# A change to a kernel

A Trainium2 kernel in raw Bass. Each change is traced through the code before it is run; then its result is given, and at the end why.

## The inputs

The reference program's inputs, by name, type and shape:

~~~text
L0_attn_x: float32 [8, 512, 256]
L0_attn_log_A_real: float32 [256, 64]
L0_attn_A_imag: float32 [256, 64]
L0_attn_C_re: float32 [256, 64]
L0_attn_C_im: float32 [256, 64]
L0_attn_log_dt: float32 [256]
L0_attn_D: float32 [256]
L0_attn_ln_w: float32 [256]
L0_attn_ln_b: float32 [256]
L0_ffn_ln_g: float32 [256]
L0_ffn_ln_b: float32 [256]
L0_ffn_rW: float32 [256, 8]
L0_ffn_rb: float32 [8]
L0_ffn_W1: float32 [8, 256, 512]
L0_ffn_b1: float32 [8, 512]
L0_ffn_W2: float32 [8, 512, 256]
L0_ffn_b2: float32 [8, 256]
~~~

## The kernel

This version passes the check below. Parts that the changes do not touch are left out, as marked.

~~~python
import concourse.bass as bass
from concourse import mybir
from concourse.alu_op_type import AluOpType as ALU
F32 = mybir.dt.float32
F32R = mybir.dt.float32r
BF16 = mybir.dt.bfloat16
I32 = mybir.dt.int32
U32 = mybir.dt.uint32
ACT = mybir.ActivationFunctionType
AX = mybir.AxisListType
P = 128
B, T, H, N = 8, 512, 256, 64
E, F = 8, 512
EPS = 1e-5
KT = T // P
# ... lines 16 to 18 left out
REGION = B * T + P
LAG = 3
TILES = 2 * B * T // P + E - 1
ROWS = E * REGION
# ... lines 23 to 29 stand in the diff
class Seq:
    def __init__(self, eng, sem):
        self.eng, self.sem, self.n = eng, sem, 0
# ... lines 33 to 37 left out
TAB = E * E + 2 * (TILES + 1)
def program(nc, x, fwd_tab, inv_tab, lag_tab, swap_in, phase_in, ident_in, upper_in, tile_tab, lar, aim, cre, cim,
            ldt, d_skip, ln_w, ln_b, ffn_g, ffn_b, r_w, r_b, w1, b1, w2, b2, out, dbg=None):
    sems = {}
    def sem(name):
        if name not in sems:
            sems[name] = nc.alloc_semaphore(name)
        return sems[name]
    def at(name, shape, dt, off):
        return nc.alloc_sbuf_tensor_at(name, shape, dt, offset=BASE + off)
    o0 = 128 * KB + 64
# ... lines 49 to 53 left out
    xs = [at(f"xs{b}", [P, 4, H], F32, k * KB) for b, k in enumerate((80, 84, 88, 92, 96, 100, 112, 116))]
    kf = at("kf", [P, 2, KT, H], F32, 104 * KB)
    zn = [at(f"zn{i}", [P, 4, W], F32, 120 * KB + 4 * i * 4 * W) for i in range(2)]
    zn += [at(f"zn{i}", [P, 4, W], F32, o0 + 4 * (i - 2) * 4 * W) for i in (2, 3)]
# ... lines 58 to 60 left out
    ft = at("ft", [P, 2, 2, T], F32, o0 + 12 * KB)
# ... lines 62 to 70 left out
    zt = at("zt", [P, 2, T], F32, o0 + 66 * KB)
# ... lines 72 to 84 left out
    ident = at("ident", [P, P], F32, c0)
# ... lines 86 to 90 left out
    st = at("st", [P, 4, 4, 6], F32, c0 + 5568)
    mv = [at(f"mv{i}", [P, 4, 2], F32, c0 + 1664 + 32 * i) for i in range(4)]
    sd = at("sd", [P, 4, 4], F32, c0 + 1792)
    eps = at("eps", [P, 2], F32, c0 + 1856)
# ... lines 95 to 101 left out
    xb = at("xb", [P, B, 4], F32, c0 + 2176)
    mi = at("mi", [P, 4, 8], U32, c0 + 2304)
# ... lines 104 to 111 left out
    pos = [at(f"pos{i}", [P, 2, 4], U32, c0 + 3296 + 32 * i) for i in range(2)]
# ... lines 113 to 115 left out
    mv1 = at("mv1", [P, B, 4, 2], F32, c0 + 3680)
    mx_all = at("mx_all", [P, B, 4, E], F32, c0 + 3936)
    tab = at("tab", [1, 2, TILES + 1], I32, c0 + 4960)
    d_rep = at("d_rep", [P, H], F32, o0 + 72 * KB)
# ... lines 120 to 125 stand in the diff
    x1m = at("x1m", [P, B, 4, H], F32, 112 * KB + 64)
    b2r = at("b2r", [P, E, H], F32, o0 + 16 * KB)
    z_in = [at(f"z_in{i}", [P, W], F32, o0 + 24 * KB + 1056 * i) for i in range(2)]
    z_f = at("z_f", [P, 2, P], F32, o0 + 27 * KB)
    b1r = at("b1r", [P, E, F], F32, o0 + 28 * KB)
    y_sb = [at(f"y_sb{i}", [P, H], F32, o0 + (44 + i) * KB) for i in range(2)]
# ... lines 132 to 135 left out
    m0 = o0 + 48 * KB
    cnt = at("cnt", [P, 8, E], F32, m0)
    tri = at("tri", [P, E, E], F32, m0 + 256)
    padi = at("padi", [1, E], I32, m0 + 512)
    padf = at("padf", [1, E], F32, m0 + 544)
    rm = at("rm", [P, 2, 4, 4], F32, m0 + 576)
# ... lines 142 to 155 stand in the diff
        return psum[:, 512 * n:512 * (n + w)]
    fw = [[bank(2 * i + c).rearrange("p (k h) -> p k h", k=2) for c in range(2)] for i in range(2)]
    iv = [bank(4 + c) for c in range(2)]
    tp = [bank(6), bank(7)]
    tp_last = {B - 2: [bank(2), bank(3)], B - 1: [bank(0), bank(1)]}
    ps_z = [bank(7 * i)[:, 0:256].rearrange("p (k t) -> p k t", k=2) for i in range(2)]
    ps_h = [bank(1 + i) for i in range(2)]
    ps_t = [bank(3 + i).rearrange("p (k t) -> p k t", k=4) for i in range(2)]
    ps_y = [bank(5 + i)[:, 0:H] for i in range(2)]
    k_wide = [bank(4 * (1 - ht), 4) for ht in range(2)]
    k_out = [bank(4 * (1 - ht), 4).rearrange("p (g c) -> p g c", g=P // GROUP) for ht in range(2)]
    def wide_bank(n):
        return bank(2 + n % 6).rearrange("p (s h) -> p s h", s=2)
# ... lines 169 to 172 left out
        return (0, 3) if odd else (1, 2)
    def kf_bank(odd, g):
        return bank(4 + 2 * odd, 2)[:, g * H:(g + 1) * H]
# ... lines 176 to 182 stand in the diff
    def hn(a):
        return a.rearrange("(t p) n -> p t n", p=P)
    def steps(step):
        for n in range(-1, B + LAG):
            step(n)
    def gate(eng):
        eng.sem_inc(sem(f"gate_{eng.engine.name}"), 1)
    class Row:
        def __init__(self, n, k):
            self.b, self.live, self.par = n + k, 0 <= n + k < B, (n + k) % 2
# ... lines 193 to 195 left out
    def tiles(eng, part):
        loaded[eng.engine.name] = {}
        for i in range(-2, 3):
            part(i, i % 2, i)
        with eng.Fori(0, (TILES - 5) // UNROLL) as j:
            loaded[eng.engine.name] = {}
            for u in range(UNROLL):
                part(j * UNROLL + (3 + u), (1 + u) % 2, u)
        loaded[eng.engine.name] = {}
        for i in range(TILES - 2, TILES + 1):
            part(i, i % 2, i)
    def load_expert(eng, e):
        eng.dma_start(w_raw[e][:, 0:1024].rearrange("p (k f) -> p k f", k=2),
                      w1[e].rearrange("(k p) f -> p k f", p=P)).then_inc(sem(f"in_w{e}"), 16)
        eng.dma_start(w_raw[e][:, 1024:2048].rearrange("p (k f) -> p k f", k=4),
# ... lines 211 to 217 stand in the diff
        return b % 2 if b < 6 else b - 4
    def live(t):
        return not isinstance(t, int) or 0 <= t < TILES
    def expert(eng, t, u):
        if u not in loaded[eng.engine.name]:
            loaded[eng.engine.name][u] = eng.value_load(tab[0:1, 1, bass.ds(t, 1)], min_val=0, max_val=E - 1)
        return loaded[eng.engine.name][u]
    def early(t, n=1):
        return isinstance(t, int) and t < n
    with nc.Block() as block:
        @block.sync
        def _(sp):
# ... lines 230 to 233 left out
            sp.dma_start(ident[:, :], ident_in).then_inc(sem("in_modes"), 16)
# ... lines 235 to 249 left out
            for b in range(4):
                sp.dma_start(xs[b][:, :, :], x[:, b]).then_inc(sem(f"in_x{b}"), 16)
            sp.dma_start(lag[:, :, :, :], lag_tab).then_inc(sem("in_lag"), 16)
            sp.wait_ge(sem("k_qf"), 4)
            for b in range(4, B):
                sp.dma_start(xs[b][:, :, :], x[:, b]).then_inc(sem(f"in_x{b}"), 16)
            sp.dma_start(ft[:, :, :, :], fwd_tab).then_inc(sem("in_tab"), 16)
            sp.dma_start(it[:, :, :, :], inv_tab).then_inc(sem("in_tab"), 16)
            sp.wait_ge(sem("k_mm"), 2)
            for e in range(3):
# ... lines 260 to 277 stand in the diff
            sp.wait_ge(sem("inv_mm"), B)
            for e in range(E):
# ... lines 280 to 288 stand in the diff
                sp.wait_ge(sem(f"scattered{par}"), 64 * 6)
            load_expert(sp, 7)
            sp.wait_ge(sem("pad_set"), 1)
# ... lines 292 to 297 stand in the diff
                    sp.wait_ge(sem("tz_mm"), t - 1)
                    sp.wait_ge(sem("dest_ready"), t - 1)
                sp.dma_start(z_in[par][:, :], z_rows[bass.ds(row, P), :]).then_inc(sem(f"z_in{par}"), 16)
            sp.wait_ge(sem("tab_ready"), 1)
            sp.wait_ge(sem("pads"), 16 * E)
            for i in (2, 3):
                sp.wait_ge(sem(f"scattered{i}"), 128)
# ... lines 305 to 328 stand in the diff
            sp.wait_ge(sem("stored"), 16 * B)
        @block.scalar
        def _(act):
            seq = Seq(act, sem("act_seq"))
            def sigma(row, slot):
# ... lines 334 to 336 left out
                nc.scalar.activation(sd[:, slot, :], mv1[:, row.b, :, 1] if slot == 3 else mv[slot][:, :, 1], ACT.Sqrt, bias=eps[:, slot // 3:slot // 3 + 1],
                                     scale=(1.0, 1.0 / H, 1.0, (1.0 + EPS) / H)[slot]).then_inc(sem(f"sd{slot}"), 1)
            def spread(g):
                bs = slice(*SPREADS[g])
                act.wait_ge(sem("var0"), bs.stop)
                nc.scalar.activation(sdx[:, bs], mvx[:, bs, :, 1], ACT.Sqrt, bias=eps[:, 0:1]).then_inc(sem("sd0"), 1)
            def normalise(b, g):
# ... lines 344 to 346 left out
                for k in range(4):
                    last = nc.scalar.activation(xn[b % 3][:, k], xs[b][:, k], ACT.Identity, bias=rsx[:, b, 4 + k:5 + k],
                                                scale=rsx[:, b, k:k + 1])
# ... lines 350 to 360 left out
            nc.scalar.activation(sm[:, 0], quant[:, 1, :, 0, :], ACT.Tanh, scale=0.5).then_inc(sem("k_tanh"), 1)
            act.wait_ge(sem("k_tr"), 1)
            nc.scalar.copy(qt[:, :, :], bank(0).rearrange("p (q h) -> p q h", q=2)).then_inc(sem("k_qt"), 1)
            act.wait_ge(sem("k_qt"), 1)
            act.wait_ge(sem("k_ang"), 1)
            nc.scalar.activation(ang[:, :, :, :], ang[:, :, :, :], ACT.Sin, scale=TURN).then_inc(sem("k_trig"), 1)
            for i in range(QH):
                last = nc.scalar.activation(tq[:, i], qt[:, 0], ACT.Identity, bias=phase[:, 0:1], scale=PN * (i + 0.5))
# ... lines 369 to 372 left out
            nc.scalar.activation(turn_p[:, :, :], vp[:, PH:PN], ACT.Identity, bias=rnd[:, 0:1]).then_inc(sem("k_kp"), 1)
            for u in range(2):
                act.wait_ge(sem("k_yq"), u + 1)
                nc.scalar.activation(turn_q[:, 8 * u:8 * u + 8], tq[:, 8 * u:8 * u + 8], ACT.Identity,
                                     bias=rnd[:, 0:1]).then_inc(sem("k_kq"), 1)
            act.wait_ge(sem("k_fp"), 1)
            nc.scalar.activation(turn_p[:, :, :], vp[:, PH:PN], ACT.Sin, scale=-TURN).then_inc(sem("k_sin_p"), 1)
            for u in range(2):
                act.wait_ge(sem("k_fq"), u + 1)
                qs = slice(8 * u, 8 * u + 8)
                nc.scalar.activation(tq[:, qs], tq[:, qs], ACT.Sin, scale=-TURN).then_inc(sem("k_sin_q"), 1)
            def fine_half(u):
                for i in range(16 * u, 16 * u + 16):
                    last = nc.scalar.activation(mag_q[:, i], qt[:, 1], ACT.Exp, scale=float(PN * coarse(i)))
# ... lines 387 to 389 left out
            for i in range(PN):
                last = nc.scalar.activation(mag_p[:, i], qt[:, 1], ACT.Exp, scale=float(fine(i)))
# ... lines 392 to 400 left out
            def renormalise(row):
                act.wait_ge(sem("x1_mean"), row.b + 1)
                for k in range(4):
                    last = nc.scalar.activation(dump[:, k], xs[row.b][:, k], ACT.Square, bias=mv1[:, row.b, k, 0:1],
                                                accum_out=mv1[:, row.b, k, 1:2])
                last.then_inc(sem("var3"), 1)
                sigma(row, 3)
                act.wait_ge(sem("st_x1"), row.b + 1)
                if row.b < 2:
# ... lines 410 to 415 stand in the diff
                for k in range(4):
                    last = nc.scalar.activation(zn[buf(row.b)][:, k, 0:H], xs[row.b][:, k],
                                                ACT.Identity, bias=rs[:, 3, 4 + k:5 + k], scale=rs[:, 3, k:k + 1])
                last.then_inc(sem("zn_ready"), 1)
# ... lines 420 to 422 left out
            def step(n):
                inv, cur, tail = (Row(n, k) for k in (0, -1, -2))
                if cur.live:
                    sigma(cur, 2)
                    act.wait_ge(sem("st_r"), cur.b + 1)
                    for k in range(4):
                        last = nc.scalar.activation(r[:, k], r[:, k], ACT.Identity, bias=rs[:, 2, 4 + k:5 + k],
                                                    scale=rs[:, 2, k:k + 1])
                    last.then_inc(sem("r_norm"), 1)
                if tail.live:
# ... lines 433 to 435 left out
                    for k in range(2):
                        nc.scalar.activation(zt[:, k, :], route(tail.b)[k], ACT.Identity, bias=gb[:, 1, k:k + 1],
                                             scale=gb[:, 0, k:k + 1]).then_inc(sem("zt_ready"), 1)
                for e in HIGH.get(n, ()):
                    split_high(e)
                if cur.live:
                    act.wait_ge(sem("o_mean"), cur.b + 1)
                    for k in range(4):
                        last = nc.scalar.activation(dump[:, k], o[:, k], ACT.Square, bias=mv[1][:, k, 0:1],
# ... lines 445 to 447 left out
                if inv.live:
# ... lines 449 to 452 left out
                if cur.live:
# ... lines 454 to 458 left out
            spread(2)
            for b in range(4, B):
                normalise(b, 2)
# ... lines 462 to 468 stand in the diff
            def part(i, par, u):
                t, q = i + 2, par
                if live(t):
                    act.wait_ge(sem("tz_mm"), t + 1)
                    if not early(t):
                        act.wait_ge(sem("z_split"), t)
                    for k in range(2):
                        last = nc.scalar.activation(z_f[:, k], ps_z[q][:, k], ACT.Identity, bias=gb[:, 1, k:k + 1],
                                                    scale=gb[:, 0, k:k + 1])
                    last.then_inc(sem("zf_ready"), 1)
                t, q = i, par
                if live(t):
                    act.wait_ge(sem("th_mm"), t + 1)
                    if not early(t, 2):
                        act.wait_ge(sem("l2_mm"), t - 1)
                    nc.scalar.copy(h_hl[q][:, 0], ps_t[q]).then_inc(sem("h_high"), 1)
                t, q = i + 1, 1 - par
                if live(t):
                    act.wait_ge(sem("hb_ready"), t + 1)
# ... lines 488 to 528 stand in the diff
            V = nc.vector
            def do(ins, fill=iter(())):
                seq.inc(ins)
                for other in fill:
                    other()
                    break
                seq.wait()
            def stats(src, slot):
                for k in range(4):
                    last = V.bn_stats(st[:, slot, k, :], src(k))
                do(last)
                for k in range(4):
                    last = V.bn_aggr(mv[slot][:, k, :], st[:, slot, k, :])
                last.then_inc(sem(f"var{slot}"), 1)
            def statistics(b):
# ... lines 544 to 546 left out
                for k in range(4):
                    last = V.bn_stats(st[:, b % 4, k, :], xs[b][:, k])
                do(last)
                for k in range(4):
                    last = V.bn_aggr(mvx[:, b, k, :], st[:, b % 4, k, :])
                last.then_inc(sem("var0"), 1)
            def scales(g):
                dve.wait_ge(sem("sd0"), g + 1)
                bs = slice(*SPREADS[g])
                do(V.reciprocal(rsx[:, bs, 0:4], sdx[:, bs]))
# ... lines 557 to 564 left out
            V.memset(eps[:, 0:1], EPS)
            V.memset(eps[:, 1:2], EPS * EPS)
# ... lines 567 to 572 left out
            def twice(a):
                return a.unsqueeze(1).to_broadcast([P, 2, N])
            def pair(a):
                return a.unsqueeze(1).to_broadcast([P, 2, 2, N])
# ... lines 577 to 715 left out
            def place(row):
# ... lines 717 to 726 left out
                with nc.allow_low_precision(reason="one term of each sum is not zero, and it is a whole number"):
                    V.tensor_reduce(pos[row.par][:, :, :], prod[:, :, :, :], AX.X, ALU.add).then_inc(sem("pos_ready"), 1)
            def step(n):
# ... lines 730 to 747 left out
                if cur.live:
# ... lines 749 to 755 left out
                    V.tensor_scalar(mv[1][:, :, 0], st[:, 1, 0, 0:4], -1.0 / H, None, ALU.mult).then_inc(sem("o_mean"), 1)
# ... lines 757 to 760 left out
                if cur.live:
                    do(inverse(cur, 1))
                    V.tensor_tensor(xb[:, cur.b], mv[1][:, :, 0], rs[:, 1, 0:4], ALU.mult).then_inc(sem("st_o"), 1)
                    for k in range(4):
                        last = V.scalar_tensor_tensor(xs[cur.b][:, k], o[:, k], rs[:, 1, k:k + 1], xs[cur.b][:, k], ALU.mult,
                                                      ALU.add, accum_out=st[:, 3, 0, k:k + 1])
                    last.then_inc(sem("x1_ready"), 1)
                    dve.wait_ge(sem("x1_ready"), cur.b + 1)
                    V.tensor_scalar(mv1[:, cur.b, :, 0], st[:, 3, 0, 0:4], -1.0 / H, None, ALU.mult).then_inc(sem("x1_mean"), 1)
                for e in LOW.get(n, ()):
                    split_low(e)
                if tail.live and n != B:
                    choose(tail)
                if cur.live:
                    do(inverse(cur, 3))
                    V.tensor_tensor(rs[:, 3, 4:8], mv1[:, cur.b, :, 0], rs[:, 3, 0:4], ALU.mult).then_inc(sem("st_x1"), 1)
# ... lines 777 to 790 left out
            dve.wait_ge(sem("zn_ready"), B)
            dve.wait_ge(sem("cnt_mm"), 1)
            do(V.tensor_copy(cnt[:, 0], tp[1][:, 0:E]))
            V.memset(zpad[:, 0:H], 0.0)
            V.memset(zpad[:, H + 1:W], -1.0)
            V.tensor_scalar(zpad[:, H:H + 1], tok[:, 0, 0:1], 1.0 / (4 * B), float(TRASH), ALU.mult, ALU.add)
# ... lines 797 to 802 left out
            do(V.tensor_tensor(tri[:, :, :], tri[:, :, :], cnt[:, 1].unsqueeze(1).to_broadcast([P, E, E]), ALU.mult))
            do(V.tensor_reduce(cnt[:, 2], tri[:, :, :], AX.X, ALU.add))
            NT = TILES + 1
            do(V.tensor_tensor(cmp_t[:, :, :], cnt[:, 2].unsqueeze(1).to_broadcast([P, NT, E]),
                               iot[:, 0].unsqueeze(2).to_broadcast([P, NT, E]), ALU.is_le))
            do(V.tensor_tensor(cmp_n[:, :, :], cmp_t[:, :, :], cnt[:, 1].unsqueeze(1).to_broadcast([P, NT, E]), ALU.mult))
            V.tensor_reduce(tf[:, 0], cmp_t[:, :, :], AX.X, ALU.add)
            do(V.tensor_reduce(tf[:, 1], cmp_n[:, :, :], AX.X, ALU.add))
# ... lines 811 to 813 left out
            do(V.scalar_tensor_tensor(tf[0:1, 0], tf[0:1, 1], -float(P), tf[0:1, 2], ALU.mult, ALU.add))
            V.tensor_scalar(tab[:, 0], tf[0:1, 0], padf[:, E - 1:E], None, ALU.min).then_inc(sem("tab_ready"), 1)
            for e in LOW[B + LAG]:
# ... lines 817 to 843 stand in the diff
                    V.tensor_tensor(dest[:, bass.ds(t, 1)], z_in[q][:, H:H + 1], flag[:, :],
                                    ALU.add).then_inc(sem("dest_ready"), 1)
                    dve.wait_ge(sem("zf_ready"), t + 1)
                    if not early(t, 2):
                        dve.wait_ge(sem("l1_mm"), t - 1)
                    V.tensor_copy(z_hl[q][:, 0], z_f[:, :, :]).then_inc(sem("z_high"), 1)
                    dve.wait_ge(sem("z_high"), t + 1)
                    V.tensor_tensor(z_hl[q][:, 1], z_f[:, :, :], z_hl[q][:, 0].bitcast(F32),
                                    ALU.subtract).then_inc(sem("z_split"), 1)
                t, q = i + 1, 1 - par
                if live(t):
                    e = expert(dve, t, u + 1)
                    dve.wait_ge(sem("l1_mm"), t + 1)
                    if not early(t):
                        dve.wait_ge(sem("hg_ready"), t)
                    V.tensor_tensor(hb[:, :], ps_h[q], b1r[:, bass.ds(e, 1)].rearrange("p a f -> p (a f)"),
                                    ALU.add).then_inc(sem("hb_ready"), 1)
                t, q = i, par
                if live(t):
                    dve.wait_ge(sem("h_high"), t + 1)
                    V.tensor_tensor(h_hl[q][:, 1], ps_t[q], h_hl[q][:, 0].bitcast(F32),
                                    ALU.subtract).then_inc(sem("h_split"), 1)
                t, q = i - 1, 1 - par
                if live(t):
# ... lines 868 to 925 stand in the diff
            def combine(row, u):
                n, par = row.b * 2 + u, row.par
                pool.wait_ge(sem("mult_done"), n + 1)
                ks = slice(2 * u, 2 * u + 2)
                G.tensor_tensor(yf[par][:, 0, ks], yf[par][:, 0, ks], tmp[u][:, 0],
                                ALU.subtract).then_inc(sem("yf_ready"), 1)
                G.tensor_tensor(yf[par][:, 1, ks], yf[par][:, 1, ks], tmp[u][:, 1],
                                ALU.add).then_inc(sem("yf_ready"), 1)
            def fold(b):
                pool.wait_ge(sem("xn_ready"), b + 1)
                G.tensor_tensor(pm[b][:, 0], xn[b % 3][:, 0:2], xn[b % 3][:, 2:4], ALU.add).then_inc(sem("pm_ready"), 1)
                G.tensor_tensor(pm[b][:, 1], xn[b % 3][:, 0:2], xn[b % 3][:, 2:4], ALU.subtract).then_inc(sem("pm_ready"), 1)
            def scatter(row, lo, hi):
                pool.wait_ge(sem("pos_ready"), row.b + 1)
                for i in range(lo, hi):
                    pool.indirect_dma_start(z_rows, bass.IndirectOffsetOnAxis(ap=pos[row.par][:, i // 4, i % 4:i % 4 + 1], axis=0),
                                            zn[buf(row.b)][:, i % 4], None).then_inc(sem(f"scattered{buf(row.b)}"), 16)
            def step(n):
                nxt, cur, tail, last_tail = (Row(n, k) for k in (1, 0, -2, -LAG))
                if cur.live and cur.b:
# ... lines 946 to 948 left out
                if last_tail.live and n != B + 1:
                    scatter(last_tail, 0, 5)
                if nxt.live:
# ... lines 952 to 956 left out
                if last_tail.live and n != B + 1:
# ... lines 958 to 960 left out
                for b in FOLDS.get(n, ()):
                    fold(b)
# ... lines 963 to 992 stand in the diff
            for q in range(4):
                if q % 2 == 0:
                    pe.wait_ge(sem("k_quant" if q else "k_ua"), 1)
                for ht in range(2):
                    last = TE.transpose(bank(0, 2)[:, q * H + ht * P:q * H + ht * P + P],
                                        quant[:, q, ht].rearrange("p d n -> p (d n)"), ident[:, :])
# ... lines 999 to 1001 left out
            for n in range(PN // 2):
# ... lines 1003 to 1006 left out
                TE.matmul(wide_bank(n), swap[:, 0] if plus else ident[:, :], by_re[:, 2 * u:2 * u + 2], start=True, stop=False)
                TE.matmul(wide_bank(n), swap[:, 1 + plus], by_im[:, 2 * u:2 * u + 2], start=False,
                          stop=True).then_inc(sem("k_w"), 1)
            pe.wait_ge(sem("k_pf"), PN // 2)
            for ht in range(2):
                pe.wait_ge(sem("k_qf"), 3 + ht)
                for g in range(P // GROUP):
                    hs = slice(ht * P + g * GROUP, ht * P + (g + 1) * GROUP)
                    n = 1 if g % 8 == 7 else 2
                    last = TE.matmul(k_wide[ht][:, 64 * g:64 * (g + n)].rearrange("p (n s j) -> p n s j", n=n, j=GROUP),
                                     vq[:, hs, :].rearrange("p j q -> p (j q)"),
                                     vp[:, :, hs].unsqueeze(1).to_broadcast([P, n, PN, GROUP]), start=True, stop=True)
                last.then_inc(sem("k_mm"), 1)
            def fwd(row, u):
# ... lines 1021 to 1024 left out
                for c in range(2):
                    for k in range(2):
                        kt = 2 * u + k
                        for t in range(2):
                            last = TE.matmul(fw[u][c][:, k], ft[:, c, t, kt * P:(kt + 1) * P], pm[row.b][:, c, t],
# ... lines 1030 to 1032 left out
            for ht in range(2):
                pe.wait_ge(sem("kt_dve"), ht + 1)
                pe.wait_ge(sem("kt_act"), ht + 1)
                for odd in range(2):
                    for g in range(4):
                        for l in range(2):
                            last = TE.matmul(kf_bank(odd, g)[:, ht * P:ht * P + P], lag[:, of_parity(odd)[l], g, :],
# ... lines 1040 to 1058 left out
            def turn(row):
                pe.wait_ge(sem("zn_ready"), row.b + 1)
# ... lines 1061 to 1067 left out
            def step(n):
# ... lines 1069 to 1100 left out
                if cur.live:
# ... lines 1102 to 1105 left out
            TE.matmul(tp[1][:, 0:E], upper[:, 1, :], carry_b[:, :], start=True, stop=True).then_inc(sem("cnt_mm"), 1)
            def part(i, par, u):
                e1 = expert(pe, i + 1, u + 1) if live(i + 1) else 0
                e2 = expert(pe, i - 1, u - 1) if live(i - 1) else 0
                t, q = i + 2, par
                if live(t):
                    pe.wait_ge(sem(f"z_in{q}"), (t - q) * 8 + 16)
                    if not early(t, 2):
                        pe.wait_ge(sem("zf_ready"), t - 1)
                    for k in range(2):
                        last = TE.transpose(ps_z[q][:, k], z_in[q][:, k * P:(k + 1) * P], ident[:, :])
                    last.then_inc(sem("tz_mm"), 1)
                t, q = i + 1, 1 - par
                if live(t):
                    if early(t):
                        pe.wait_ge(sem("w_low"), E)
                    pe.wait_ge(sem("z_split"), t + 1)
                    if not early(t, 2):
                        pe.wait_ge(sem("hb_ready"), t - 1)
                    n = 0
                    for k in range(2):
                        for a, c in ((0, 0), (0, 1), (1, 0)):
                            last = TE.matmul(ps_h[q], z_hl[q][:, a, k], w_at(e1, c, k * F, F), start=n == 0, stop=n == 5)
                            n += 1
                    last.then_inc(sem("l1_mm"), 1)
                t, q = i, par
                if live(t):
                    pe.wait_ge(sem("hg_ready"), t + 1)
                    if not early(t, 2):
                        pe.wait_ge(sem("h_split"), t - 1)
                    for k in range(4):
                        last = TE.transpose(ps_t[q][:, k], hg[q][:, k * P:(k + 1) * P], ident[:, :])
                    last.then_inc(sem("th_mm"), 1)
                t, q = i - 1, 1 - par
                if live(t):
                    pe.wait_ge(sem("h_split"), t + 1)
                    if not early(t, 2):
                        pe.wait_ge(sem("y_ready"), t - 1)
                    n = 0
                    for k in range(4):
                        for a, c in ((0, 0), (0, 1), (1, 0)):
                            last = TE.matmul(ps_y[q], h_hl[q][:, a, k], w_at(e2, c, 1024 + k * H, H), start=n == 0, stop=n == 11)
                            n += 1
# ... lines 1149 to 1172 stand in the diff
    return QH - 1 - i if i < QH else i
def lag_of(tile, to, q):
    return PN * coarse(q) + fine(tile // 2 * PH + 2 * to + tile % 2)
# ... lines 1176 to 1180 left out
def consts():
    import numpy as np
    t = np.arange(T // 2)
    k = np.concatenate([np.arange(T // 2), T - 1 - np.arange(T // 2)])
    ang = np.pi / 2048 * (((2 * k[None, :] + 1) * (2 * t[:, None] - 511)) % 4096)
    f = np.stack([np.cos(ang), -np.sin(ang)])
    fwd = f.reshape(2, 2, P, T).transpose(2, 0, 1, 3)
    inv = (f / T).transpose(0, 2, 1).reshape(2, KT, P, T // 2).transpose(2, 0, 1, 3)
    l = np.arange(T)
    rows = np.array([lag_of(i // P, i // QN % 4, i % QN) for i in range(T)])
    a2 = np.pi / 1024 * (((2 * k[None, :T // 2] + 1) * l[:, None]) % 2048)
# ... lines 1192 to 1197 left out
    nt = TILES + 1
# ... lines 1199 to 1203 left out
def kernel(**inputs):
# ... lines 1205 to 1208 left out
    half = [x[:, :T // 2], x[:, :T // 2 - 1:-1]]
# ... lines 1210 to 1214 left out
    for i, a in enumerate(arrays):
        name = f"in_{i}_dram"
        given[name] = np.ascontiguousarray(a)
        args.append(nc.dram_tensor(name, given[name].shape, mybir.dt.from_np(given[name].dtype), kind="ExternalInput").ap())
    out = nc.dram_tensor("out_dram", (P, B, 4, H), F32, kind="ExternalOutput").ap()
# ... lines 1220 to 1223 left out
~~~

## The check

Each version is built for the chip and then run in the instruction-level simulator with its race detector on. The run must end, and the outputs must be finite and agree with the reference within bounds. A version can fail by a data race, a semaphore race, a deadlock, NaN or inf, wrong values, a read of memory that it has not written, or a refusal by the build. The simulator fills memory that was never written with NaN and refuses most reads of bytes that still belong to an earlier tile.

## Change 1, to the kernel above

~~~diff
--- before.py
+++ after.py
@@ -23,7 +23,7 @@
 ROUND = 12582912.0
 TURN = 6.283185
 W = H + 2
-TRASH = 2 * B * T
+TRASH = B * T
 UNROLL = 6
 KB = 1024
 BASE = 16512
@@ -120,6 +120,10 @@
     tab_e = at("tab_e", [P, TILES + 1], F32, c0 + 5952)
     dest = at("dest", [P, TILES + 1], U32, c0 + 6240)
     dst = [at(f"dst{i}", [P, 1], U32, c0 + 6528 + 32 * i) for i in range(2)]
+    row_of = at("row_of", [P, TILES + 1], U32, o0 + 71 * KB + 256)
+    widx = [at(f"widx{i}", [P, 1], U32, o0 + 71 * KB + 32 * i) for i in range(2)]
+    wt = [at(f"wt{i}", [P, 1], F32, o0 + 71 * KB + 64 + 32 * i) for i in range(2)]
+    yw = [at(f"yw{i}", [P, H], F32, o0 + (69 + i) * KB) for i in range(2)]
     flag = at("flag", [P, 1], F32, c0 + 6592)
     ws = at("ws", [P, E, 2, 2048], F32R, 0)
     w_raw = [at(f"w_raw{e}", [P, 2048], F32, (16 * e + 8) * KB) for e in range(E)]
@@ -142,14 +146,13 @@
     mvm = [at(f"mvm{i}", [P, 4, 2], F32, m0 + 704 + 32 * i) for i in range(2)]
     wsm = at("wsm", [P, B, 4, E], F32, m0 + KB)
     wgt = at("wgt", [P, 4, B, 4], F32, m0 + 2 * KB)
-    rsm = at("rsm", [P, 4, B, 4], F32, m0 + 2 * KB + 512)
+    rsm = at("rsm", [P, 2, B, 4], F32, m0 + 2 * KB + 512)
     zpad = at("zpad", [P, W], F32, m0 + 3 * KB)
     cmp_t = at("cmp_t", [P, TILES + 1, E], F32, o0 + 57 * KB)
     cmp_n = at("cmp_n", [P, TILES + 1, E], F32, o0 + 60 * KB)
     tf = at("tf", [P, 3, TILES + 1], F32, o0 + 63 * KB)
     iot = at("iot", [P, 2, TILES + 1], F32, o0 + 65 * KB)
-    ya = at("ya", [P, B, 2, 4, H], F32, 0)
-    diag = [at(f"diag{i}", [P, 2, 4, P], F32, o0 + (28 + 4 * i) * KB) for i in range(2)]
+    yr = at("yr", [P, B, 4, H], F32, 0)
     acc = at("acc", [P, B, 4, H], F32, 64 * KB)
     psum = nc.alloc_psum_tensor("psum", [P, 8 * 512], F32)
     def bank(n, w=1):
@@ -176,7 +179,8 @@
     def w_at(e, c, at_, n):
         return ws[:, bass.ds(e, 1), c, at_:at_ + n].rearrange("p a n -> p (a n)")
     z_rows = nc.dram_tensor("z_rows", [ROWS, W], F32, kind="Internal").ap()
-    y_rows = nc.dram_tensor("y_rows", [TRASH + P, H], F32, kind="Internal").ap()
+    y_rows = nc.dram_tensor("y_rows", [B * T + P, H], F32, kind="Internal").ap()
+    w_rows = nc.dram_tensor("w_rows", [2 * B * T, 1], F32, kind="Internal").ap()
     x1_dram = nc.dram_tensor("x1_dram", [P, B, 4, H], F32, kind="Internal").ap()
     def rep(a, parts=P):
         return bass.AP(a.tensor, a.offset, [[0, parts]] + [list(q) for q in a.ap])
@@ -211,7 +215,7 @@
                       w2[e].rearrange("(k p) f -> p k f", p=P)).then_inc(sem(f"in_w{e}"), 16)
     def back(n):
         return n * -1 + (B - 1)
-    ps_mix = [bank(2 * i, 2) for i in range(2)]
+    y_tok = y_rows[0:TRASH, :].rearrange("(p b k) h -> p b k h", b=B, k=4)
     def route(b):
         return tp_last.get(b, tp)
     def buf(b):
@@ -260,18 +264,20 @@
                 load_expert(sp, e)
             sp.wait_ge(sem("fwd_mm"), 8)
             load_expert(sp, 3)
+            def store_rows(lo, hi):
+                for b in range(lo, hi):
+                    sp.wait_ge(sem("x1_ready"), b + 1)
+                    sp.dma_start(x1_dram[:, b], xs[b][:, :, :]).then_inc(sem("x1_stored"), 16)
+                    sp.wait_ge(sem("zn_ready"), b + 1)
+                    sp.dma_start(y_tok[:, b], zn[buf(b)][:, :, 0:H]).then_inc(sem(f"zn_stored{buf(b)}"), 16)
+                sp.wait_ge(sem("x1_stored"), 16 * hi)
+            store_rows(0, 4)
+            load_expert(sp, 5)
+            store_rows(4, 5)
             sp.wait_ge(sem("kf_mm"), 2)
             sp.wait_ge(sem("fwd_mm"), 16)
             load_expert(sp, 4)
-            def store_x1(lo, hi):
-                for b in range(lo, hi):
-                    sp.wait_ge(sem("x1_ready"), b + 1)
-                    sp.dma_start(x1_dram[:, b], xs[b][:, :, :]).then_inc(sem("x1_stored"), 16)
-                sp.wait_ge(sem("x1_stored"), 16 * hi)
-            store_x1(0, 4)
-            sp.wait_ge(sem("zn_ready"), 4)
-            load_expert(sp, 5)
-            store_x1(4, 6)
+            store_rows(5, 6)
             sp.wait_ge(sem("zn_ready"), 6)
             sp.wait_ge(sem("mult_done"), 2 * B)
             load_expert(sp, 6)
@@ -280,9 +286,7 @@
                 sp.dma_start(b1r[:, e], rep(b1[e])).then_inc(sem("in_b"), 16)
             for e in range(E):
                 sp.dma_start(b2r[:, e], rep(b2[e])).then_inc(sem("in_b"), 16)
-            store_x1(6, 8)
-            sp.wait_ge(sem("zn_ready"), B)
-            sp.wait_ge(sem("x1_ready"), B)
+            store_rows(6, 8)
             sp.dma_start(tri[:, :, :], tile_tab[:, 0:E * E].rearrange("p (a b) -> p a b", a=E)).then_inc(sem("in_e"), 16)
             sp.dma_start(iot[:, :, :], tile_tab[:, E * E:TAB].rearrange("p (a b) -> p a b", a=2)).then_inc(sem("in_e"), 16)
             for par in range(2):
@@ -292,6 +296,7 @@
             behind = [sp.value_load(padi[0:1, e:e + 1], min_val=0, max_val=ROWS - P) for e in range(E)]
             for e in range(E):
                 sp.dma_start(z_rows[bass.ds(behind[e], P), :], zpad[:, :]).then_inc(sem("pads"), 16)
+            sp.dma_start(y_rows[TRASH:TRASH + P, :], zpad[:, 0:H]).then_inc(sem("trash_set"), 16)
             def load_z(t, par):
                 row = sp.value_load(tab[0:1, 0, bass.ds(t, 1)], min_val=0, max_val=ROWS - P)
                 if not (isinstance(t, int) and t < 2):
@@ -305,24 +310,21 @@
             load_z(0, 0)
             load_z(1, 1)
             sp.dma_start(x1m[:, 4:8], x1_dram[:, 4:8]).then_inc(sem("x1_in"), 16)
+            sp.wait_ge(sem("wgt_ready"), 1)
+            sp.dma_start(w_rows.rearrange("(c p n) o -> p c (n o)", c=2, p=P),
+                         wgt[:, 0:2].rearrange("p c b k -> p c (b k)")).then_inc(sem("w_stored"), 16)
             with sp.Fori(0, (TILES - 3) // 2) as j:
                 load_z(j * 2 + 2, 0)
                 load_z(j * 2 + 3, 1)
             load_z(TILES - 1, 0)
             sp.wait_ge(sem("l2_mm"), TILES)
-            sp.wait_ge(sem("x1_in"), 16)
             sp.wait_ge(sem("y_out0"), 16 * ((TILES + 1) // 2))
             sp.wait_ge(sem("y_out1"), 16 * (TILES // 2))
-            y_tok = y_rows[0:TRASH, :].rearrange("(c p b k) h -> p b c (k h)", c=2, b=B, k=4)
             for n in range(B):
-                if n >= 2:
-                    sp.wait_ge(sem(f"y0_in{n % 2}"), 16 * (n // 2))
-                    sp.wait_ge(sem(f"y1_in{n % 2}"), 16 * (n // 2))
-                if n == 3:
+                if n == 2:
+                    sp.wait_ge(sem("x1_in"), 16)
                     sp.dma_start(x1m[:, 0:4], x1_dram[:, 0:4]).then_inc(sem("x1_in"), 16)
-                for c in (1, 0):
-                    sp.dma_start(ya[:, n, c], y_tok[:, B - 1 - n, c].rearrange("p (k h) -> p k h", k=4)).then_inc(
-                        sem(f"y{c}_in{n % 2}"), 16)
+                sp.dma_start(yr[:, n], y_tok[:, B - 1 - n]).then_inc(sem(f"y_in{n}"), 16)
             for n in range(B):
                 sp.wait_ge(sem("m_out"), n + 1)
                 sp.dma_start(out[:, B - 1 - n], acc[:, n]).then_inc(sem("stored"), 16)
@@ -410,6 +412,7 @@
                     act.wait_ge(sem("pm_ready"), 2 * B)
                 elif row.b < 6:
                     act.wait_ge(sem(f"scattered{row.par}"), 64 * (row.b - row.par))
+                    act.wait_ge(sem(f"zn_stored{row.par}"), 8 * (row.b - row.par))
                 elif row.b == 6:
                     act.wait_ge(sem("fwd_mm"), 2 * B)
                 nc.scalar.copy(zn[buf(row.b)][:, :, H], tok[:, row.b])
@@ -462,7 +465,6 @@
             steps(step)
             split_high(E - 1)
             act.wait_ge(sem("pad_set"), 1)
-            nc.scalar.activation(rsm[:, 0], mv1[:, :, :, 1], ACT.Sqrt, bias=eps[:, 0:1], scale=1.0 / H).then_inc(sem("rsm_sd"), 1)
             act.wait_ge(sem("wsm_sub"), 1)
             nc.scalar.activation(wsm[:, :, :, :], wsm[:, :, :, :], ACT.Exp).then_inc(sem("wsm_exp"), 1)
             nc.scalar.activation(dump[:, 0, 0:1], eps[:, 0:1], ACT.Gelu)
@@ -488,41 +490,26 @@
                     if not early(t, 2):
                         act.wait_ge(sem("th_mm"), t - 1)
                     nc.scalar.activation(hg[q][:, :], hb[:, :], ACT.Gelu).then_inc(sem("hg_ready"), 1)
+                t, q = i - 2, par
+                if live(t):
+                    act.wait_ge(sem("y_ready"), t + 1)
+                    gate(act)
+                    act.wait_ge(sem(f"w_in{q}"), (t - q) * 8 + 16)
+                    if not early(t, 2):
+                        act.wait_ge(sem(f"y_out{q}"), (t - q) * 8)
+                    nc.scalar.activation(yw[q][:, :], y_sb[q][:, :], ACT.Identity, scale=wt[q][:, 0:1]).then_inc(sem("yw_ready"), 1)
             tiles(act, part)
-            def base(n):
-                b = back(n)
+            part(TILES + 1, (TILES + 1) % 2, TILES + 1)
+            def close(n):
+                act.wait_ge(sem("m_var"), n + 1)
+                nc.scalar.activation(rm[:, n % 2, 0, :], mvm[n % 2][:, :, 1], ACT.Sqrt, bias=eps[:, 0:1]).then_inc(sem("m_sd"), 1)
+                act.wait_ge(sem("m_rs"), n + 1)
                 for k in range(4):
-                    last = nc.scalar.activation(acc[:, bass.ds(n, 1), k].rearrange("p a h -> p (a h)"),
-                                                x1m[:, bass.ds(b, 1), k].rearrange("p a h -> p (a h)"), ACT.Identity,
-                                                bias=rsm[:, 1, bass.ds(b, 1), k], scale=rsm[:, 0, bass.ds(b, 1), k])
-                last.then_inc(sem("m_base"), 1)
-            def close(b, par):
-                act.wait_ge(sem("m_var"), b + 1)
-                nc.scalar.activation(rm[:, par, 0, :], mvm[par][:, :, 1], ACT.Sqrt, bias=eps[:, 0:1]).then_inc(sem("m_sd"), 1)
-                act.wait_ge(sem("m_rs"), b + 1)
-                for k in range(4):
-                    row = acc[:, bass.ds(b, 1), k].rearrange("p a h -> p (a h)")
-                    last = nc.scalar.activation(row, row, ACT.Identity,
-                                                bias=rm[:, par, 2, k:k + 1], scale=rm[:, par, 1, k:k + 1])
+                    last = nc.scalar.activation(acc[:, n, k], yr[:, n, k], ACT.Identity,
+                                                bias=rm[:, n % 2, 2, k:k + 1], scale=rm[:, n % 2, 1, k:k + 1])
                 last.then_inc(sem("m_fin"), 1)
-            act.wait_ge(sem("rsm_ready"), 1)
-            act.wait_ge(sem("l2_mm"), TILES)
-            act.wait_ge(sem("x1_in"), 16)
-            base(0)
-            base(1)
-            with act.Fori(0, 1) as j:
-                base(j * 2 + 2)
-                close(j * 2, 0)
-                base(j * 2 + 3)
-                close(j * 2 + 1, 1)
-            act.wait_ge(sem("x1_in"), 32)
-            with act.Fori(1, B // 2 - 1) as j:
-                base(j * 2 + 2)
-                close(j * 2, 0)
-                base(j * 2 + 3)
-                close(j * 2 + 1, 1)
-            close(6, 0)
-            close(7, 1)
+            for n in range(B):
+                close(n)
         @block.vector
         def _(dve):
             seq = Seq(dve, sem("dve_seq"))
@@ -817,27 +804,25 @@
                 split_low(e)
             V.tensor_tensor(wsm[:, :, :, :], mx_all[:, :, :, :], mx_all[:, :, :, 0:1].to_broadcast([P, B, 4, E]),
                             ALU.subtract).then_inc(sem("wsm_sub"), 1)
-            dve.wait_ge(sem("rsm_sd"), 1)
-            do(V.reciprocal(rsm[:, 0], rsm[:, 0]))
-            do(V.tensor_tensor(rsm[:, 1], mv1[:, :, :, 0], rsm[:, 0], ALU.mult))
             dve.wait_ge(sem("wsm_exp"), 1)
-            do(V.tensor_reduce(rsm[:, 2], wsm[:, :, :, :], AX.X, ALU.add))
-            do(V.reciprocal(rsm[:, 3], rsm[:, 2]))
+            do(V.tensor_reduce(rsm[:, 0], wsm[:, :, :, :], AX.X, ALU.add))
+            do(V.reciprocal(rsm[:, 1], rsm[:, 0]))
             for c in range(2):
-                last = V.tensor_tensor(wgt[:, c], wsm[:, :, :, c], rsm[:, 3], ALU.mult)
+                last = V.tensor_tensor(wgt[:, c], wsm[:, :, :, c], rsm[:, 1], ALU.mult)
             do(last)
             do(V.tensor_tensor(wgt[:, 2], wgt[:, 0], wgt[:, 1], ALU.add))
             do(V.tensor_scalar(wgt[:, 2], wgt[:, 2], 1e-8, None, ALU.max))
             do(V.reciprocal(wgt[:, 3], wgt[:, 2]))
             for c in range(2):
                 last = V.tensor_tensor(wgt[:, c], wgt[:, c], wgt[:, 3], ALU.mult)
-            last.then_inc(sem("rsm_ready"), 1)
-            dve.wait_ge(sem("rsm_ready"), 1)
+            last.then_inc(sem("wgt_ready"), 1)
+            dve.wait_ge(sem("wgt_ready"), 1)
             dve.wait_ge(sem("in_b"), 32 * E)
             def part(i, par, u):
                 t, q = i + 2, par
                 if live(t):
                     dve.wait_ge(sem(f"z_in{q}"), (t - q) * 8 + 16)
+                    V.tensor_copy(row_of[:, bass.ds(t, 1)], z_in[q][:, H:H + 1])
                     V.tensor_scalar(flag[:, :], z_in[q][:, H + 1:W], tab_e[:, bass.ds(t, 1)], float(B * T),
                                     ALU.is_equal, ALU.mult).then_inc(sem("flag_set"), 1)
                     dve.wait_ge(sem("flag_set"), t + 1)
@@ -868,58 +853,33 @@
                     e = expert(dve, t, u - 1)
                     dve.wait_ge(sem("l2_mm"), t + 1)
                     if not early(t, 2):
-                        dve.wait_ge(sem(f"y_out{q}"), (t - q) * 8)
-                    gate(dve)
-                    V.tensor_copy(dst[q][:, :], dest[:, bass.ds(t, 1)])
+                        dve.wait_ge(sem("yw_ready"), t - 1)
                     V.tensor_tensor(y_sb[q][:, :], ps_y[q], b2r[:, bass.ds(e, 1)].rearrange("p a f -> p (a f)"),
                                     ALU.add).then_inc(sem("y_ready"), 1)
             tiles(dve, part)
-            def mix(b, par):
-                dve.wait_ge(sem("m_base"), b + 1)
-                dve.wait_ge(sem("m_sum"), b + 1)
-                row = acc[:, bass.ds(b, 1)].rearrange("p a k h -> p (a k h)")
-                V.tensor_tensor(row, row, ps_mix[par], ALU.add).then_inc(sem("m_mixed"), 1)
-                dve.wait_ge(sem("m_mixed"), b + 1)
-                gate(dve)
+            def spread_of(n):
+                dve.wait_ge(sem(f"y_in{n}"), 16)
+                if n > 1:
+                    dve.wait_ge(sem("m_sd"), n - 1)
                 for k in range(4):
-                    last = V.bn_stats(st[:, par, k, :], acc[:, bass.ds(b, 1), k].rearrange("p a h -> p (a h)"))
-                last.then_inc(sem("m_stat"), 1)
-                dve.wait_ge(sem("m_stat"), b + 1)
-                gate(dve)
+                    last = V.bn_stats(st[:, n % 4, k, :], yr[:, n, k])
+                do(last)
                 for k in range(4):
-                    last = V.bn_aggr(mvm[par][:, k, :], st[:, par, k, :])
+                    last = V.bn_aggr(mvm[n % 2][:, k, :], st[:, n % 4, k, :])
                 last.then_inc(sem("m_var"), 1)
-            def scale(b, par):
-                dve.wait_ge(sem("m_sd"), b + 1)
-                V.reciprocal(rm[:, par, 1, :], rm[:, par, 0, :]).then_inc(sem("m_inv"), 1)
-                dve.wait_ge(sem("m_inv"), b + 1)
-                V.scalar_tensor_tensor(rm[:, par, 2, :], mvm[par][:, :, 0], -1.0, rm[:, par, 1, :], ALU.mult,
-                                       ALU.mult).then_inc(sem("m_sh"), 1)
-                dve.wait_ge(sem("m_sh"), b + 1)
-                gate(dve)
-                V.tensor_tensor(rm[:, par, 2, :], rm[:, par, 2, :], xb[:, bass.ds(back(b), 1)].rearrange("p a k -> p (a k)"),
-                                ALU.add).then_inc(sem("m_rs"), 1)
-            def add(n):
-                dve.wait_ge(sem("m_fin"), n + 1)
-                row = acc[:, bass.ds(n, 1)]
-                V.tensor_tensor(row, row, x1m[:, bass.ds(back(n), 1)], ALU.add).then_inc(sem("m_out"), 1)
-            mix(0, 0)
-            for n in range(3):
-                mix(n + 1, (n + 1) % 2)
-                scale(n, n % 2)
-                if n:
-                    add(n - 1)
-            dve.wait_ge(sem("x1_in"), 32)
-            with dve.Fori(1, B // 2 - 1) as j:
-                mix(j * 2 + 2, 0)
-                scale(j * 2 + 1, 1)
-                add(j * 2)
-                mix(j * 2 + 3, 1)
-                scale(j * 2 + 2, 0)
-                add(j * 2 + 1)
-            scale(B - 1, 1)
-            add(B - 2)
-            add(B - 1)
+            def scale(n):
+                par = n % 2
+                dve.wait_ge(sem("m_sd"), n + 1)
+                if n > 1:
+                    dve.wait_ge(sem("m_fin"), n - 1)
+                do(V.reciprocal(rm[:, par, 1, :], rm[:, par, 0, :]))
+                do(V.scalar_tensor_tensor(rm[:, par, 2, :], mvm[par][:, :, 0], -1.0, rm[:, par, 1, :], ALU.mult, ALU.mult))
+                V.tensor_tensor(rm[:, par, 2, :], rm[:, par, 2, :], xb[:, B - 1 - n], ALU.add).then_inc(sem("m_rs"), 1)
+            spread_of(0)
+            for n in range(B):
+                if n + 1 < B:
+                    spread_of(n + 1)
+                scale(n)
         @block.gpsimd
         def _(pool):
             G = nc.gpsimd
@@ -963,30 +923,50 @@
             for b in range(4):
                 fold(b)
             steps(step)
+            def gather_w(t, q):
+                pool.wait_ge(sem("dest_ready"), t + 1)
+                if not early(t, 2):
+                    pool.wait_ge(sem(f"w_in{q}"), (t - q) * 8)
+                gate(pool)
+                G.tensor_copy(widx[q][:, :], dest[:, bass.ds(t, 1)]).then_inc(sem("widx_set"), 1)
+                pool.wait_ge(sem("widx_set"), t + 1)
+                gate(pool)
+                pool.indirect_dma_start(wt[q][:, 0:1], None, w_rows,
+                                        bass.IndirectOffsetOnAxis(ap=widx[q][:, 0:1], axis=0)).then_inc(sem(f"w_in{q}"), 16)
             def scatter_y(t, q):
-                pool.wait_ge(sem("y_ready"), t + 1)
+                pool.wait_ge(sem("yw_ready"), t + 1)
                 if not early(t):
                     pool.wait_ge(sem(f"y_out{1 - q}"), (t + q) * 8)
                 gate(pool)
+                G.tensor_copy(dst[q][:, :], row_of[:, bass.ds(t, 1)]).then_inc(sem("dst_set"), 1)
+                pool.wait_ge(sem("dst_set"), t + 1)
+                gate(pool)
                 pool.indirect_dma_start(y_rows, bass.IndirectOffsetOnAxis(ap=dst[q][:, 0:1], axis=0),
-                                        y_sb[q][:, :], None).then_inc(sem(f"y_out{q}"), 16)
+                                        yw[q][:, :], None, compute_op=ALU.add).then_inc(sem(f"y_out{q}"), 16)
+            pool.wait_ge(sem("w_stored"), 16)
+            gather_w(0, 0)
+            gather_w(1, 1)
+            for b in range(B - 2):
+                pool.wait_ge(sem(f"zn_stored{b % 2}"), 16 * (b // 2 + 1))
+            for i in (2, 3):
+                pool.wait_ge(sem(f"zn_stored{i}"), 16)
+            pool.wait_ge(sem("trash_set"), 16)
             scatter_y(0, 0)
-            with pool.Fori(0, (TILES - 1) // 2) as j:
+            gather_w(2, 0)
+            with pool.Fori(0, (TILES - 3) // 2) as j:
                 scatter_y(j * 2 + 1, 1)
+                gather_w(j * 2 + 3, 1)
                 scatter_y(j * 2 + 2, 0)
-            def weights(n, par):
-                if not early(n, 2):
-                    pool.wait_ge(sem("m_sum"), n - 1)
-                w = wgt[:, 0:2, bass.ds(back(n), 1)].rearrange("p c a k -> p c (a k)")
-                G.tensor_tensor(diag[par][:, :, :, :], ident[:, :].unsqueeze(1).unsqueeze(1).to_broadcast([P, 2, 4, P]),
-                                w.unsqueeze(3).to_broadcast([P, 2, 4, P]), ALU.mult).then_inc(sem("m_diag"), 1)
-            pool.wait_ge(sem("rsm_ready"), 1)
-            pool.wait_ge(sem("hb_ready"), TILES)
-            weights(0, 0)
-            weights(1, 1)
-            with pool.Fori(1, B // 2) as j:
-                weights(j * 2, 0)
-                weights(j * 2 + 1, 1)
+                gather_w(j * 2 + 4, 0)
+            scatter_y(TILES - 2, 1)
+            scatter_y(TILES - 1, 0)
+            def add(n):
+                pool.wait_ge(sem("m_fin"), n + 1)
+                if n % 4 == 0:
+                    pool.wait_ge(sem("x1_in"), 16 + 4 * n)
+                G.tensor_tensor(acc[:, n], acc[:, n], x1m[:, B - 1 - n], ALU.add).then_inc(sem("m_out"), 1)
+            for n in range(B):
+                add(n)
         @block.tensor
         def _(pe):
             TE = nc.tensor
@@ -1149,24 +1129,6 @@
                     last.then_inc(sem("l2_mm"), 1)
             pe.wait_ge(sem("tab_ready"), 1)
             tiles(pe, part)
-            def mix(n, par):
-                pe.wait_ge(sem("m_diag"), n + 1)
-                pe.wait_ge(sem(f"y1_in{par}"), n * 8 + 16 - 8 * par)
-                pe.wait_ge(sem(f"y0_in{par}"), n * 8 + 16 - 8 * par)
-                if not early(n, 2):
-                    pe.wait_ge(sem("m_mixed"), n - 1)
-                for k in range(4):
-                    for c in (1, 0):
-                        last = TE.matmul(ps_mix[par][:, k * H:(k + 1) * H], diag[par][:, c, k],
-                                         ya[:, bass.ds(n, 1), c, k].rearrange("p a h -> p (a h)"),
-                                         start=c == 1, stop=c == 0)
-                last.then_inc(sem("m_sum"), 1)
-            pe.wait_ge(sem("y_ready"), TILES)
-            mix(0, 0)
-            mix(1, 1)
-            with pe.Fori(1, B // 2) as j:
-                mix(j * 2, 0)
-                mix(j * 2 + 1, 1)
 def fine(i):
     return PH - 1 - i if i < PH else i
 def coarse(i):
~~~

### Trace

1. Diff in order.
 - `TRASH` becomes 4096.
 - New SBUF: `row_of`, `widx`, `wt`, `yw` at o0+69..72 KB.
 - `rsm` shrinks; `ya` and `diag` go; `yr` sits at 0.
 - `y_rows` becomes 4224 rows; `w_rows` is new; `ps_mix` goes, `y_tok` moves up.
 - sync: `store_x1` becomes `store_rows`, which also stores `zn` to `y_tok` on `zn_stored{buf}`; `trash_set`, `w_stored` and `y_in{n}` are new.
 - scalar: a `zn_stored` wait in `renormalise`; an `yw` stage and an extra `part(TILES + 1)`; a shorter `close`.
 - vector: `rsm_ready` becomes `wgt_ready`; `row_of` copy; new `y_sb` wait; `spread_of` and `scale`.
 - gpsimd: `gather_w`, accumulating `scatter_y`, final `add`.
 - tensor: `mix` goes.

2. Tile counts. `TILES` = 2·8·512/128 + 7 = 71. Gathers: 0, 1, 2, then `Fori(0, 34)` gives j*2+3 and j*2+4, so 3..70. Scatters: 0, then 1..68, then 69 and 70. Scalar parts cover i = -2..2, 3..68, 69..71, then 72, so `t = i - 2` reaches 70 with q = 0. All 71 tiles are covered once.

3. Can the new chain stall? Scalar part i waits `y_ready` i-1, produced by vector part i-1. Vector part i waits `yw_ready` i-2, produced by scalar part i-1. Gather t follows scatter t-2, which needs `yw_ready` t-1. In the loop's first trip scalar has t=1, q=1 and waits `y_out1` >= 0, which is met at once. `w_stored` needs `wgt_ready`, which comes before vector's tile loop. No cycle appears.

4. Reuse of the small buffers. Gather 3 rewrites `wt[1]` after scatter 1 waited `yw_ready` 2, so its reader is done. `widx[1]` is rewritten after `w_in1` >= (3-1)·8 = 16. `dst[0]` for t=2 follows scatter 1's wait `y_out0` >= 16. `yw[0]` for t=2 waits `y_out0` >= 16. These close.

5. Does accumulation lose additions? Scatter t waits the other parity: t=1 needs `y_out0` 16, t=2 needs `y_out1` 16, t=3 needs `y_out0` 32. Each DMA therefore has the full count of its predecessor, as the Trainium skill's DMA page requires for accumulating DMAs on the same bytes. The DMA is issued from gpsimd, the legal place. One tile belongs to one expert, and the pad rows are meant to run from TRASH upward, set by `zpad`; the `tok` values are not printed.

6. Initial contents. Pool waits `zn_stored0` and `zn_stored1` up to 48, `zn_stored2` and `zn_stored3` at 16, and `trash_set`, all before scatter 0. So `y_rows` is initialised under the additions. `w_rows` covers 8192 rows and pad indices fall at 4096 upward, written data. The `(c p n)` order with n = b·4+k matches the old `(c p b k)` order.

7. Is the base value still right? `zn` uses slot 3 with scale (1+EPS)/H and bias EPS², where the old base used 1/H and EPS. The relative difference is of order EPS, which should be small.

8. The final phase. `add(0)` waits `x1_in` 16 and reads b=7; `add(4)` waits 32 and reads b=3; this matches the two loads. `yr` loads follow `l2_mm` 71 and both `y_out` totals. `rm[0]` at n=2 is rewritten after `m_var` 3, issued after `scale(0)`. `rm[par,2]` waits `m_fin` n-1. These close.

9. Now the new reads of `zn`. `sp.dma_start(y_tok[:, b], zn[buf(b)][:, :, 0:H])` reads `zn` until `zn_stored` rises. `buf` gives 0,1,0,1,0,1,2,3. Scalar waits `zn_stored{par}` >= 8·(b-par) for b = 2..5: b=4 waits 32 on `zn_stored0`, which covers the stores of b=0 and 2. The stores of b=4 and b=5 get no scalar wait.
 What overwrites those bytes next? `zn[0]` is at 120 KB, 4·258·4 = 4128 bytes; `zn[1]` follows, ending below 128.1 KB. `w_raw[7]` is at (16·7+8) = 120 KB, 8192 bytes, so it covers all of `zn[0]` and most of `zn[1]`.
 Before `load_expert(sp, 7)` sync waits `scattered{par}` at 384: that covers the indirect reads (8 per row, 128 each, three rows) but not the new store. `store_rows` ends with `x1_stored`, which counts only the x1 stores, and each x1 store is issued before the zn store of the same b. `zn_ready` precedes the store and says nothing about its completion.

10. The same question for `zn[2]` and `zn[3]`: they lie at o0 and o0+4128, ending at o0+8256. `x1m` starts at 112 KB + 64; b=4 starts 16 KB later, exactly o0. `sp.dma_start(x1m[:, 4:8], x1_dram[:, 4:8])` writes o0..o0+16 KB, over both buffers. Sync's waits in front include `pad_set`, `tab_ready`, `pads` and `scattered2/3` at 128. None is `zn_stored2` or `zn_stored3`; only gpsimd waits for those, and nothing from gpsimd after that point reaches sync before this load.

11. Does the common sync queue order the store's read and the load's write? The Trainium skill's DMA page says that two DMAs through the same engine are not ordered, and that the author's ordering is the completion semaphore; completion is not FIFO per issuing engine. The kernel itself follows this: `sp.wait_ge(sem("x1_stored"), 16 * hi)` stands in front of loads over `xs`. So the pairs in steps 9 and 10 are accesses of the same SBUF bytes that no printed line orders. Could another semaphore carry it indirectly? `pads` and `in_e` count other DMAs, and `scattered` counts gpsimd's; none follows a `zn_stored` wait for b = 4..7.

12. Space: `yw` o0+69..71 KB, `widx` and `wt` to +128 bytes, `row_of` 288 bytes from +256, all below `d_rep` at 72 KB. `yw[0]` overlaps the tail of `zt` (66..70 KB), whose use ends with routing, long before. Other tenants are in lines left out.

13. Forecast: counts, indices and the accumulation chain hold. The weakest place is the missing `zn_stored` wait on sync before expert 7's load and before the `x1m[:, 4:8]` load. It gives a write-after-read conflict between DMAs, which a race detector should report whatever the timing. A pass would need the checker to treat DMAs from one queue as ordered.

Verdict before the run: it fails with a data race (chance of passing: 27 in 100).

### Result

The version passed the check.

## Why change 1 passed

A near version deadlocked:

~~~text
DeadlockException: Deadlock detected!
simulate(): machine quiescent with 12 timeline(s) still parked — deadlock:
  Core 0: ACT waits for SP, SP waits for PE, PE waits for ACT.
  The program has branches, so an instruction said to be still to come may never run.
  Core 0: ACT is stuck at I-826 (TensorCopy, kernel.py:417): zn_stored0 (Sem127) is 0 and must be >= 16. SP I-244 (DMACopy, kernel.py:275) would add 16, but comes 3 instructions after I-239, where SP is stuck; 2 more instructions would add to it.
[cut]
~~~

From that version to this one:

~~~diff
--- before.py
+++ after.py
@@ -265,7 +265,4 @@
             sp.wait_ge(sem("fwd_mm"), 8)
             load_expert(sp, 3)
-            sp.wait_ge(sem("kf_mm"), 2)
-            sp.wait_ge(sem("fwd_mm"), 16)
-            load_expert(sp, 4)
             def store_rows(lo, hi):
                 for b in range(lo, hi):
@@ -277,5 +274,9 @@
             store_rows(0, 4)
             load_expert(sp, 5)
-            store_rows(4, 6)
+            store_rows(4, 5)
+            sp.wait_ge(sem("kf_mm"), 2)
+            sp.wait_ge(sem("fwd_mm"), 16)
+            load_expert(sp, 4)
+            store_rows(5, 6)
             sp.wait_ge(sem("zn_ready"), 6)
             sp.wait_ge(sem("mult_done"), 2 * B)
~~~

The place likeliest to break is sync's position when scalar reaches `act.wait_ge(sem(f"zn_stored{row.par}"), 8 * (row.b - row.par))`. Rows 2 and 3 need 16, rows 4 and 5 need 32: the stores of rows 0 to 3.

The near version put `sp.wait_ge(sem("fwd_mm"), 16)` and `load_expert(sp, 4)` before every row store. Its message shows ACT at I-826 with `zn_stored0` 0 of 16, and the supplying I-244 behind I-239, where SP waits for PE. PE waits for ACT. The wait at I-239 is likely `fwd_mm` 16. Here `store_rows(0, 4)` stands before that wait, so the needed increments come first.

Reuse of `zn` also holds. The hazard is a later write over bytes that a store reads. The Trainium skill's DMA page says a later descriptor's completion on one engine's queue guarantees earlier ones have finished reading. These copies have 128 partitions, so k = 16. The waits on `x1_stored` 128 (rows 6 and 7 were issued after the zn stores of rows 4 and 5) and on `pads` cover those reads. How the race detector orders them is not printed.

On a chip. No chip run of this version is shown, and a pass in the simulator leaves that open.

The trace in hindsight. Step 11 went wrong; the addresses, counts and waits listed in steps 9 and 10 hold. Step 11 took "two DMAs through the same engine are not ordered" as covering a read followed by a write. The same passage guarantees finished reading once a later descriptor completes.

`sp.wait_ge(sem("x1_stored"), 16 * hi)` with hi = 8 waits for DMAs issued after the zn stores of rows 4, 5 and 6. `sp.wait_ge(sem("pads"), 16 * E)` waits for DMAs issued after row 7's. So step 11's "none follows" looked for a wait on `zn_stored` and overlooked these. Step 13 inherits the error.

Step 3 tested only the tile loop for stalls. No step set scalar's `zn_stored` waits against sync's `fwd_mm` 16 wait, although step 9 computed their values.

Step 7's "should be small" needs a row variance well above `EPS`; it was not computed.

To carry over. When a new DMA store gates buffer reuse, check that its issuing queue reaches it without waiting on work behind that gate. For later overwrites of the store's source, check whether a waited later DMA on the same queue and all the same engines already proves the read finished.
